# A change to a kernel

A Trainium2 kernel in raw Bass. Each change is traced through the code before it is run; then its result is given, and at the end why.

## The inputs

From the reference program:

~~~python
kernel_name = 'mk_early_fusion_d1_tok_img1024_r4_c20d71'
~~~

The reference program's inputs, by name, type and shape:

~~~text
x: float32 [64, 3, 112, 112]
txt: float32 [64, 32, 256]
L0_tok_W1: float32 [768, 256]
L0_tok_b1: float32 [256]
L0_tok_W2: float32 [256, 256]
L0_tok_b2: float32 [256]
L0_attn_w_attn: float32 [768, 256]
L0_attn_w_proj: float32 [256, 256]
L0_ffn_ln1_w: float32 [256]
L0_ffn_ln1_b: float32 [256]
L0_ffn_ln2_w: float32 [256]
L0_ffn_ln2_b: float32 [256]
L0_ffn_attn_gate_w: float32 [256, 8]
L0_ffn_q_w: float32 [8, 256, 128]
L0_ffn_q_b: float32 [8, 128]
L0_ffn_k_w: float32 [256, 128]
L0_ffn_k_b: float32 [128]
L0_ffn_v_w: float32 [256, 128]
L0_ffn_v_b: float32 [128]
L0_ffn_o_w: float32 [8, 128, 256]
L0_ffn_o_b: float32 [8, 256]
L0_ffn_rel_table: float32 [129, 128]
L0_ffn_ff_gate_w: float32 [256, 16]
L0_ffn_ff_w1: float32 [16, 256, 128]
L0_ffn_ff_b1: float32 [16, 128]
L0_ffn_ff_w2: float32 [16, 128, 256]
L0_ffn_ff_b2: float32 [16, 256]
~~~

## The kernel

This version passes the check below. Parts that the changes do not touch are left out, as marked.

~~~python
from contextlib import ExitStack
from itertools import islice
import concourse.bass as bass
from concourse import mybir
F32 = mybir.dt.float32
BF16 = mybir.dt.bfloat16
ALU = mybir.AluOpType
ACT = mybir.ActivationFunctionType
AX = mybir.AxisListType
NSEQ, NPATCH, NTEXT = 64, 49, 32
T = NPATCH + NTEXT
D = 256
DC = D // 128
PATCH = 3 * 16 * 16
PC = PATCH // 128
NB = 4
G = NSEQ // NB
GT = NB * T
GP = NB * NPATCH
NT = 3
TT = GT // NT
# ... lines 22 to 26 left out
RW = 2 * T - 1
KW = T + RW
# ... lines 29 to 35 stand in the diff
        self.sem, self.per = handle, per
    def at(self, g, n):
        return g * self.per + n
def build(nc, A, out):
    ctx = ExitStack()
    with ctx:
        def sb(name, shape, dt=F32):
            return ctx.enter_context(nc.sbuf_tensor(name, shape, dt))
        def bank(name):
            return ctx.enter_context(nc.psum_tensor(name, [128, 512], F32))
        def signal(name, per=1):
            return Signal(ctx.enter_context(nc.semaphore(name)), per)
        tok_w1 = sb("tok_w1", [128, PC, D])
        tok_w2 = sb("tok_w2", [128, DC, D])
# ... lines 50 to 52 left out
        wqkv = sb("wqkv", [128, DC, 3 * D])
        wproj = sb("wproj", [128, DC, D])
        ln1 = sb("ln1", [128, 2, DC])
        ln2 = sb("ln2", [128, 2, DC])
# ... lines 57 to 63 left out
        moa_ow = sb("moa_ow", [128, EA, D])
        moa_ob = sb("moa_ob", [EA, D])
        rel = sb("rel", [128, NREL])
        ff_gw = sb("ff_gw", [128, DC, EF])
        ff_w1 = sb("ff_w1", [128, DC, EF, FH])
        ff_b1 = sb("ff_b1", [128, EF])
        ff_w2 = sb("ff_w2", [128, EF, D])
        ff_b2 = sb("ff_b2", [3 * EF, D])
        ident = sb("ident", [128, 128])
# ... lines 73 to 76 left out
        neg_half = sb("neg_half", [TT, NT])
        xT = sb("xT", [128, PC, GP])
        tanh_t = sb("tanh_t", [128, DC, GP])
        pre_t = sb("pre_t", [128, DC, GP])
        h1T = tanh_t
        hT = sb("hT", [128, DC, NB, T])
        h_res = sb("h_res", [TT, NT, D])
        pad = sb("pad", [TT, 1])
        stats = sb("stats", [TT, NT, 6])
        meanvar = sb("meanvar", [TT, NT, 2])
# ... lines 87 to 92 stand in the diff
        s1max = sb("s1max", [T, 2, NH])
        p1T = sb("p1T", [T, NH, T])
        y_rec = sb("y_rec", [T, NH])
        yT = sb("yT", [128, DC, GT])
        src = sb("src", [TT, NT, D])
        qeT = sb("qeT", [128, EA, GT])
# ... lines 99 to 102 left out
        lg = sb("lg", [TT, NT * EF])
        one1 = sb("one1", [TT, NT * EF])
        one2 = sb("one2", [TT, NT * EF])
        tmp = sb("tmp", [TT, NT * EF])
        lg2 = sb("lg2", [TT, NT * EF])
# ... lines 108 to 116 left out
        gates1T = sb("gates1T", [EA, GT])
# ... lines 118 to 125 left out
        moa_x = sb("moa_x", [TT, NT, D])
# ... lines 127 to 129 left out
        gparts = sb("gparts", [TT, NT, 3, EF])
        y1 = ctxT[0:T].rearrange("p e t -> p (e t)")[:, 0:NB * D].rearrange("p (b d) -> p b d", b=NB)
        sel32 = sr[0:3 * EF].rearrange("p b e t -> p (b e t)")[:, 0:EF * FH]
        base = sb("base", [TT, NT, D])
        xn2T = sb("xn2T", [128, DC, GT])
        g2T = sb("g2T", [3 * EF, GT])
        g2Tb = sb("g2Tb", [3 * EF, GT], BF16)
# ... lines 137 to 140 left out
        pa = [bank(f"pa{i}") for i in range(4)]
        p_up = bank("p_up")
        p_gate = bank("p_gate")
        p_acc = [bank(f"p_acc{i}") for i in range(2)]
# ... lines 145 to 158 left out
        qk_ps = signal("qk_ps", 4)
# ... lines 160 to 177 left out
        g2T_ps = signal("g2T_ps")
# ... lines 179 to 183 left out
        nT_act = signal("nT_act", 2)
# ... lines 185 to 199 left out
        g2T_act = signal("g2T_act")
        relu_act = signal("relu_act", EF)
        acc_act = signal("acc_act", DC)
        a_step = signal("a_step", 0)
# ... lines 204 to 210 stand in the diff
        res_dve = signal("res_dve", 2)
        v2_dve = signal("v2_dve")
        lg_dve = signal("lg_dve", 2)
# ... lines 214 to 219 left out
        moa_dve = signal("moa_dve", 2)
        gparts_dve = signal("gparts_dve")
        hid_dve = signal("hid_dve", EF)
        out_dve = signal("out_dve", 2)
# ... lines 224 to 228 left out
        EARLY = [(tok_w1, "tok_w1"), (tok_w2, "tok_w2"), (tok_b1, "tok_b1"), (tok_b2, "tok_b2"), (ident, "ident"),
                 (wqkv, "wqkv"), (parity, "parity"), (alibi, "alibi"), (wproj, "wproj")]
        LATE = [(ln1, "ln1"), (ln2, "ln2"), (moa_gw, "moa_gw"), (moa_qw, "moa_qw"), (moa_qb, "moa_qb"),
                (moa_kw, "moa_kw"), (moa_kb, "moa_kb"), (moa_vw, "moa_vw"), (moa_ow, "moa_ow"),
                (moa_ob, "moa_ob"), (rel, "rel"), (rank, "rank"), (ff_gw, "ff_gw"), (ff_w1, "ff_w1"),
# ... lines 234 to 242 left out
        def _(sp):
# ... lines 244 to 249 left out
            sp.dma_start(hT[:, 0, :, NPATCH:T], A["txt"][0, :, 0]).then_inc(txt_in.sem, 16)
            sp.dma_start(hT[:, 1, :, NPATCH:T], A["txt"][0, :, 1]).then_inc(txt_in.sem, 16)
# ... lines 252 to 256 left out
            def body(g, do_b, do_next):
                if do_next:
# ... lines 259 to 261 left out
                    for c in range(DC):
                        sp.dma_start(hT[:, c, :, NPATCH:T], A["txt"][g + 1, :, c]).then_inc(txt_in.sem, 16)
# ... lines 264 to 272 left out
            sp.wait_ge(out_free.sem, 16 * (G + 1))
            sp.wait_ge(rel_out.sem, 16 * NB * G)
# ... lines 275 to 284 stand in the diff
                pe.wait_ge(x_in.sem, x_in.at(g, 16))
                for m in range(DC):
                    for c in range(PC):
                        last = mm(pa[m][:, 0:GP], tok_w1[:, c, m * 128:(m + 1) * 128], xT[:, c, :],
                                  start=(c == 0), stop=(c == PC - 1))
                    last.then_inc(u_ps.sem, 1)
            def embeddings(g):
# ... lines 292 to 298 stand in the diff
                pe.wait_ge(txt_in.sem, txt_in.at(g, 16 * DC))
                pe.wait_ge(hT_act.sem, hT_act.at(g, DC))
                flat = hT[:, :, :, :].rearrange("p c b t -> p c (b t)")
                for t in range(NT):
                    for m in range(DC):
                        last = nc.tensor.transpose(pa[t // 2][0:TT, (t % 2) * D + m * 128:(t % 2) * D + (m + 1) * 128],
                                                   flat[:, m, t * TT:(t + 1) * TT], ident[:, :])
# ... lines 306 to 321 stand in the diff
                        last = mm(pa[b][0:T, 0:D], nT[:, c, b * T:(b + 1) * T], wqkv[:, c, 2 * D:3 * D],
                                  start=(c == 0), stop=(c == DC - 1))
                    last.then_inc(v_ps.sem, 1)
            def body(g, do_b, do_next):
                left = iter(UNITS if do_b else [])
                gb = g - 1
                def fill(n):
                    nonlocal left, gb
                    for kind, e in islice(left, n):
                        if kind == "up":
                            if e == 0:
                                pe.wait_ge(xn2T_act.sem, xn2T_act.at(gb, 2))
                                pe.wait_ge(g2T_act.sem, g2T_act.at(gb, 1))
                            if e:
                                pe.wait_ge(hid_dve.sem, hid_dve.at(gb, e))
                            mm(p_gate[:, 0:GT], sel[:, e, :], g2Tb[:, :], start=True, stop=True)
                            if e:
                                pe.wait_ge(relu_act.sem, relu_act.at(gb, e))
                            for c in range(DC):
                                last = mm(p_up[:, 0:GT], ff_w1[:, c, e, :], xn2T[:, c, :],
                                          start=(c == 0), stop=(c == DC - 1))
                            last.then_inc(up_ps.sem, 1)
                        else:
                            pe.wait_ge(hid_dve.sem, hid_dve.at(gb, e + 1))
                            for m in range(DC):
                                mm(p_acc[m][:, 0:GT], ff_w2[:, e, m * 128:(m + 1) * 128], hid[:, e % 2, :],
                                   start=(e == 0), stop=False)
                            if e == EF - 1:
# ... lines 350 to 355 stand in the diff
                    pe.wait_ge(acc_act.sem, acc_act.at(gb, DC))
                    for t in range(NT):
                        dst = (p_up, p_up, p_gate)[t][0:TT, (t % 2) * D:(t % 2 + 1) * D]
                        for m in range(DC):
                            last = nc.tensor.transpose(dst[:, m * 128:(m + 1) * 128],
                                                       moeT[:, m, t * TT:(t + 1) * TT], ident[:, :])
                        if t:
                            last.then_inc(out_ps.sem, 1)
                def s1_scores(b):
# ... lines 365 to 370 left out
                    for i in range(HR):
                        for r in range(4):
                            c, par = i // 2, i % 2
                            rows = slice(32 * r, 32 * r + 32)
                            last = mm(pa[r][0:T, i * T:(i + 1) * T], qT[rows, c, par, b * T:(b + 1) * T],
                                      kT[rows, c, b * T:(b + 1) * T], start=True, stop=True,
                                      tile_position=(32 * r, 0))
                    last.then_inc(s1_ps.sem, 1)
                def p1_transposes(b):
# ... lines 380 to 384 left out
                    for j in range(NH):
                        last = nc.tensor.transpose(pa[j // 6][0:T, (j % 6) * T:(j % 6 + 1) * T],
                                                   s1[:, b % 2, j, :], ident[0:T, 0:T])
                        if j in (5, 11, NH - 1):
                            last.then_inc(p1T_ps.sem, 1)
                def y1_product(b):
                    for j in range(NH):
# ... lines 392 to 397 left out
                        last = mm(pa[3][0:T, head * (HD1 + 1):(head + 1) * (HD1 + 1)], p1T[:, j, :],
                                  v_aug[:, b, head, :], start=True, stop=True)
# ... lines 400 to 419 stand in the diff
                        last = nc.tensor.transpose(pa[m][:, b * T:(b + 1) * T], y1[:, b, m * 128:(m + 1) * 128],
                                                   ident[0:T, 0:T])
                    last.then_inc(yT_ps.sem, 1)
                fill(1)
                pe.wait_ge(yT_act.sem, yT_act.at(g, DC))
                for t in range(NT):
                    for c in range(DC):
                        last = mm(pa[2 + t // 2][0:TT, (t % 2) * D:(t % 2 + 1) * D], yT[:, c, t * TT:(t + 1) * TT],
# ... lines 428 to 436 stand in the diff
                if not do_b:
                    pe.wait_ge(w_late.sem, W_LATE)
                    pe.wait_ge(const_done.sem, 2)
                for b in range(NB):
                    for c in range(DC):
                        last = mm(pa[0][0:T, b * EA:(b + 1) * EA], nT[:, c, b * T:(b + 1) * T], moa_gw[:, c, :],
                                  start=(c == 0), stop=(c == DC - 1))
                last.then_inc(lg1_ps.sem, 1)
                for c in range(DC):
                    last = mm(pa[1][:, 0:GT], moa_kw[:, c, :], nT[:, c, :], start=(c == 0), stop=(c == DC - 1))
                last.then_inc(k2_ps.sem, 1)
                for b in range(NB):
                    for c in range(DC):
                        last = mm(pa[2][0:T, b * HD:(b + 1) * HD], nT[:, c, b * T:(b + 1) * T], moa_vw[:, c, :],
                                  start=(c == 0), stop=(c == DC - 1))
                last.then_inc(v2_ps.sem, 1)
                for e in range(EA):
                    i = (e + 3) % 4
                    if e == 1:
                        pe.wait_ge(lg_dve.sem, lg_dve.at(g, 1))
# ... lines 457 to 479 left out
                def p2_transposes(b):
                    pe.wait_ge(p2_pool.sem, p2_pool.at(g, b + 1))
                    for i in range(2):
                        if b == 0:
                            pe.wait_ge(sr_act.sem, sr_act.at(g, 2 * (NB - 1) + i + 1))
                        for j in range(4):
                            last = nc.tensor.transpose(pa[i][0:T, j * T:(j + 1) * T], sr[:, b, 4 * i + j, 0:T],
                                                       ident[0:T, 0:T])
                        last.then_inc(p2T_ps.sem, 1)
                def ctx_product(b):
                    for i in range(2):
# ... lines 491 to 497 left out
                        mm(pa[2 + i][:, 0:4 * T], v2[:, b, :],
# ... lines 499 to 502 left out
                fill(3)
                for b in range(NB):
                    fill(1)
                    p2_transposes(b)
                    fill(1)
# ... lines 508 to 510 left out
                for b in range(NB):
                    last = mm(pa[1][0:EA, b * T:(b + 1) * T], gates1[:, b, :], ident[0:T, 0:T], start=True, stop=True)
                last.then_inc(g1T_ps.sem, 1)
# ... lines 514 to 555 stand in the diff
            patches(0)
# ... lines 557 to 563 stand in the diff
            A_ = nc.scalar.activation
            def hidden(g):
                for m in range(DC):
                    act.wait_ge(u_ps.sem, u_ps.at(g, m + 1))
                    A_(tanh_t[:, m, :], pa[m][:, 0:GP], ACT.Tanh, bias=tok_b1h[:, m:m + 1], scale=0.5)
                    A_(pre_t[:, m, :], pa[m][:, 0:GP], ACT.Identity, bias=tok_b1[:, m:m + 1]).then_inc(u_act.sem, 1)
# ... lines 570 to 584 stand in the diff
                    else:
                        last = A_(kT[:, i - 2, :], pa[i][:, 0:GT], ACT.Copy)
                    last.then_inc(qk_act.sem, 1)
            def values(g):
                for n, b in enumerate((2, 3, 0, 1)):
                    act.wait_ge(v_ps.sem, v_ps.at(g, n + 1))
                    A_(v_aug[:, b, :, 0:HD1], pa[b][0:T, 0:D].rearrange("p (h d) -> p h d", h=NH),
                       ACT.Copy).then_inc(v_act.sem, 1)
            def body(g, do_b, do_next):
                left = iter(UNITS if do_b else [])
                gb = g - 1
                def fill(n):
                    nonlocal left, gb
                    for kind, e in islice(left, n):
                        if kind == "up":
                            act.wait_ge(up_ps.sem, up_ps.at(gb, e + 1))
                            A_(relu_t[:, e % 2, :], p_up[:, 0:GT], ACT.Relu, bias=ff_b1[:, e:e + 1]).then_inc(relu_act.sem, 1)
                def b_end():
                    if do_b:
                        for m in range(DC):
                            act.wait_ge(acc_ps.sem, acc_ps.at(gb, m + 1))
                            A_(moeT[:, m, :], p_acc[m][:, 0:GT], ACT.Copy).then_inc(acc_act.sem, 1)
                def store():
                    if do_b:
                        act.wait_ge(out_dve.sem, out_dve.at(gb, 2))
                        act.dma_start(out[gb], out_t[:, :, :]).then_inc(out_free.sem, 16)
                def s1_soft(b):
                    act.wait_ge(s1_sub.sem, s1_sub.at(g, b + 1))
                    A_(s1[:, b % 2], s1[:, b % 2], ACT.Exp).then_inc(s1_exp.sem, 1)
                def p1_out(b):
                    for i in range(3):
                        act.wait_ge(p1T_ps.sem, p1T_ps.at(g, 3 * b + i + 1))
                        n = (6, 6, NH - 12)[i]
                        A_(p1T[:, 6 * i:6 * i + n, :], pa[i][0:T, 0:n * T].rearrange("p (h t) -> p h t", h=n),
# ... lines 619 to 641 stand in the diff
                        act.wait_ge(w_late.sem, W_LATE)
                    A_(nT[:, m, :], pa[m][:, 0:GT], ACT.Identity, scale=ln1[:, 0, m:m + 1],
                       bias=ln1[:, 1, m:m + 1]).then_inc(xnT_act.sem, 1)
                fill(1)
                act.wait_ge(k2_ps.sem, k2_ps.at(g, 1))
                A_(krel[:, :, 0:T], pa[1][:, 0:GT].rearrange("p (b t) -> p b t", b=NB), ACT.Identity,
                   bias=moa_kb[:, 0:1]).then_inc(k2_act.sem, 1)
                for e in range(EA):
                    act.wait_ge(qe_ps.sem, qe_ps.at(g, e + 1))
                    A_(qeT[:, e, :], pa[(e + 3) % 4][:, 0:GT], ACT.Identity, scale=HD ** -0.5,
                       bias=moa_qb[:, e:e + 1]).then_inc(qe_act.sem, 1)
                def s2_out(b):
                    for i in range(2):
                        act.wait_ge(sr_ps.sem, sr_ps.at(g, 4 * b + i + 1))
                        A_(sr[:, b, 2 * i:2 * i + 2, :],
                           pa[i][0:T, 0:2 * KW].rearrange("p (e k) -> p e k", e=2), ACT.Copy).then_inc(sr_act.sem, 1)
                def s2_soft(b):
                    act.wait_ge(s2_sub.sem, s2_sub.at(g, b + 1))
                    A_(sr[:, b, :, 0:T], sr[:, b, :, 0:T], ACT.Exp).then_inc(s2_exp.sem, 1)
                def p2_out(b):
                    for i in range(2):
                        act.wait_ge(p2T_ps.sem, p2T_ps.at(g, 2 * b + i + 1))
                        A_(p2T[:, 4 * i:4 * i + 4, :], pa[i][0:T, 0:4 * T].rearrange("p (e t) -> p e t", e=4),
                           ACT.Copy).then_inc(p2T_act.sem, 1)
                def ctx_out(b):
                    act.wait_ge(ctx_ps.sem, ctx_ps.at(g, 2 * b + 1))
                    A_(ctxT[:, 0:4, b * T:(b + 1) * T], pa[2][:, 0:4 * T].rearrange("p (e t) -> p e t", e=4),
                       ACT.Copy).then_inc(ctx_act.sem, 1)
                s2_out(0)
                act.wait_ge(gdiff_dve.sem, gdiff_dve.at(g, 1))
                A_(gexp[0:T, 0:NB], gdiff[0:T, 0:NB], ACT.Exp).then_inc(gexp_act.sem, 1)
# ... lines 673 to 675 left out
                fill(3)
                for b in range(NB):
                    fill(1)
# ... lines 679 to 681 left out
                    fill(1)
                    ctx_out(b)
                act.wait_ge(g1T_ps.sem, g1T_ps.at(g, 1))
# ... lines 685 to 703 stand in the diff
                    values(g + 1)
                else:
                    gb = g
                    left = iter(UNITS)
                    gates2_out()
                    fill(2 * EF)
                    b_end()
                    store()
            act.wait_ge(w_early.sem, W_EARLY)
            act.wait_ge(const_done.sem, 1)
# ... lines 714 to 720 stand in the diff
        def _(pool):
            nc.gpsimd.memset(neg_half[:, :], -0.5).then_inc(pool_const.sem, 1)
            nc.gpsimd.memset(v_aug[:, :, :, HD1:HD1 + 1], 1.0).then_inc(pool_const.sem, 1)
            def power(g, n):
                pool.wait_ge(var_dve.sem, var_dve.at(g, n))
                nc.gpsimd.tensor_tensor(rstd[:, :], vareps[:, :], neg_half[:, :], ALU.pow).then_inc(rstd_pool.sem, 1)
            def body(g, do_b, do_next):
# ... lines 728 to 732 left out
                power(g, 2)
                power(g, 3)
                def s2_sum(b):
                    pool.wait_ge(relb_in[b].sem, relb_in[b].at(g, 16))
                    nc.gpsimd.tensor_tensor(sr[:, b, :, 0:T], sr[:, b, :, 0:T], relb[:, b],
                                            ALU.add).then_inc(s2_add.sem, 1)
# ... lines 739 to 750 left out
                for b in range(1, NB):
                    s2_sum(b)
# ... lines 753 to 761 stand in the diff
        @block.vector
        def _(dve):
# ... lines 764 to 766 left out
            steps = [0]
            def step(g, ins):
# ... lines 769 to 775 stand in the diff
                V.memset(pad[:, :], 0.0)
                for t in range(NT):
# ... lines 778 to 783 stand in the diff
                                           ALU.subtract, ALU.mult)
                if done is None:
                    step(g, last)
                else:
                    last.then_inc(done.sem, 1)
            def hidden(g):
                for m in range(DC):
                    dve.wait_ge(u_act.sem, u_act.at(g, m + 1))
                    V.scalar_tensor_tensor(h1T[:, m, :], tanh_t[:, m, :], 1.0, pre_t[:, m, :], ALU.add,
# ... lines 793 to 801 stand in the diff
                gb = g - 1
                def fill(n):
                    nonlocal left, gb
                    for kind, e in islice(left, n):
                        if kind == "up":
                            dve.wait_ge(relu_act.sem, relu_act.at(gb, e + 1))
                            V.tensor_tensor(hid[:, e % 2, :], relu_t[:, e % 2, :], p_gate[:, 0:GT],
                                            ALU.mult).then_inc(hid_dve.sem, 1)
                def b_end():
                    if do_b:
                        dve.wait_ge(out_ps.sem, out_ps.at(gb, 1))
                        dve.wait_ge(out_free.sem, out_free.at(gb, 16))
                        V.tensor_tensor(out_t[:, 0:2, :], base[:, 0:2, :], p_up[0:TT, :].rearrange("p (t d) -> p t d", t=2),
                                        ALU.add).then_inc(out_dve.sem, 1)
                        dve.wait_ge(out_ps.sem, out_ps.at(gb, 2))
                        V.tensor_tensor(out_t[:, 2, :], base[:, 2, :], p_gate[0:TT, 0:D], ALU.add).then_inc(out_dve.sem, 1)
                def two_best(P, n, E, k):
# ... lines 819 to 823 left out
                    for logits, top, one in ((lg, top1, one1), (lg2, top2, one2)):
                        step(g, V.tensor_reduce(top[0:P, 0:n], v(logits), AX.X, ALU.max))
                        step(g, V.tensor_tensor(v(tmp), v(logits), wide(top), ALU.is_equal))
                        step(g, V.tensor_tensor(v(tmp), v(tmp), ranks, ALU.mult))
# ... lines 828 to 834 left out
                def gate_values(P, n, E, k, target, done):
# ... lines 836 to 840 left out
                    step(g, V.tensor_scalar(gone[0:P, 0:n], gexp[0:P, 0:n], 1.0, None, ALU.add))
                    step(g, V.reciprocal(g1[0:P, 0:n], gone[0:P, 0:n]))
                    V.tensor_tensor(g2[0:P, 0:n], g1[0:P, 0:n], gexp[0:P, 0:n], ALU.mult)
                    step(g, V.tensor_tensor(v(one1), v(one1), wide(g1), ALU.mult))
                    step(g, V.tensor_tensor(v(one2), v(one2), wide(g2), ALU.mult))
                    last = V.tensor_tensor(target, v(one1), v(one2), ALU.add)
                    if done is None:
                        step(g, last)
                    else:
                        last.then_inc(done.sem, 1)
                def s1_bias(b):
                    dve.wait_ge(s1_ps.sem, s1_ps.at(g, b + 1))
                    if b >= 2 or do_b:
                        dve.wait_ge(p1T_ps.sem, p1T_ps.at(g, 3 * (b - 1)))
                    for r in range(4):
                        last = V.tensor_tensor(s1[:, b % 2, HR * r:HR * r + HR, :],
                                               pa[r][0:T, 0:HR * T].rearrange("p (h t) -> p h t", h=HR),
                                               alibi[:, HR * r * T:HR * (r + 1) * T].rearrange("p (h t) -> p h t", h=HR),
                                               ALU.add)
# ... lines 860 to 862 left out
                def y1_out(b):
                    dve.wait_ge(y1_ps.sem, y1_ps.at(g, b + 1))
                    y = pa[3][0:T, 0:NH * (HD1 + 1)].rearrange("p (h d) -> p h d", h=NH)
                    step(g, V.reciprocal(y_rec[:, :], y[:, :, HD1]))
# ... lines 867 to 879 stand in the diff
                    V.tensor_scalar(moa_qb[:, :], moa_qb[:, :], HD ** -0.5, None, ALU.mult)
                    for b in range(NB):
                        V.tensor_copy(krel[:, b, T + T - 1 - MAXP:T + T + MAXP], rel[:, :])
                        V.tensor_copy(krel[:, b, T:T + T - 1 - MAXP], rel[:, 0:1].broadcast_to((128, T - 1 - MAXP)))
# ... lines 884 to 893 stand in the diff
                    dve.wait_ge(out_free.sem, out_free.at(gb, 16))
# ... lines 895 to 901 stand in the diff
                dve.wait_ge(v2_ps.sem, v2_ps.at(g, 1))
                V.tensor_tensor(v2[:, :, :], pa[2][0:T, :].rearrange("p (b d) -> p b d", b=NB),
                                moa_vb[:, :].unsqueeze(1).broadcast_to((T, NB, HD)), ALU.add).then_inc(v2_dve.sem, 1)
                dve.wait_ge(lg_dve.sem, lg_dve.at(g, 1))
# ... lines 906 to 914 left out
                def s2_factor(b):
                    dve.wait_ge(s2_exp.sem, s2_exp.at(g, b + 1))
                    step(g, V.tensor_reduce(s2sum[:, b, :], sr[:, b, :, 0:T], AX.X, ALU.add))
                    step(g, V.reciprocal(s2rec[:, b, :], s2sum[:, b, :]))
# ... lines 919 to 932 left out
                fill(3)
                for b in range(NB):
                    fill(1)
                    if b + 1 < NB:
                        s2_factor(b + 1)
                    if b + 2 < NB:
# ... lines 939 to 965 stand in the diff
                step(g, V.tensor_copy(ghi[:, :, :], gates2[:, :, :]))
                V.tensor_copy(gparts[:, :, 0, :], ghi[:, :, :])
                step(g, V.tensor_tensor(gates2[:, :, :], gates2[:, :, :], ghi[:, :, :], ALU.subtract))
                step(g, V.tensor_copy(gmid[:, :, :], gates2[:, :, :]))
                V.tensor_copy(gparts[:, :, 1, :], gmid[:, :, :])
                V.tensor_tensor(gparts[:, :, 2, :], gates2[:, :, :], gmid[:, :, :],
                                ALU.subtract).then_inc(gparts_dve.sem, 1)
                if do_next:
                    assert steps[0] == FIRST_STEPS + BODY_STEPS, steps[0]
                else:
                    gb = g
                    left = iter(UNITS)
                    fill(2 * EF)
                    b_end()
# ... lines 980 to 986 stand in the diff
           L0_ffn_ln1_b, L0_ffn_ln2_w, L0_ffn_ln2_b, L0_ffn_attn_gate_w, L0_ffn_q_w, L0_ffn_q_b, L0_ffn_k_w,
           L0_ffn_k_b, L0_ffn_v_w, L0_ffn_v_b, L0_ffn_o_w, L0_ffn_o_b, L0_ffn_rel_table, L0_ffn_ff_gate_w,
# ... lines 989 to 992 left out
    def rows(a, *shape):
# ... lines 994 to 996 left out
    patches = np.asarray(x).reshape(NSEQ, 3, 7, 16, 7, 16).transpose(0, 2, 4, 1, 3, 5).reshape(G, GP, PC, 128)
    text = np.asarray(txt).reshape(G, NB, NTEXT, DC, 128)
    arrays = {
        "x": patches.transpose(0, 3, 2, 1),
        "txt": text.transpose(0, 4, 3, 1, 2),
        "tok_w1": rows(L0_tok_W1), "tok_w2": rows(L0_tok_W2),
        "tok_b1": rows(L0_tok_b1), "tok_b2": rows(L0_tok_b2),
        "wqkv": rows(np.asarray(L0_attn_w_attn).T), "wproj": rows(np.asarray(L0_attn_w_proj).T),
        "ln1": np.stack([rows(L0_ffn_ln1_w), rows(L0_ffn_ln1_b)], 1),
        "ln2": np.stack([rows(L0_ffn_ln2_w), rows(L0_ffn_ln2_b)], 1),
        "moa_gw": rows(L0_ffn_attn_gate_w),
        "moa_qw": np.asarray(L0_ffn_q_w).reshape(EA, DC, 128, HD).transpose(2, 1, 0, 3),
        "moa_qb": np.asarray(L0_ffn_q_b).T,
        "moa_kw": rows(L0_ffn_k_w), "moa_kb": np.asarray(L0_ffn_k_b).reshape(HD, 1),
        "moa_vw": rows(L0_ffn_v_w), "moa_vb": np.asarray(L0_ffn_v_b).reshape(1, HD),
# ... lines 1012 to 1040 left out
~~~

## The check

Each version is built for the chip and then run in the instruction-level simulator with its race detector on. The run must end, and the outputs must be finite and agree with the reference within bounds. A version can fail by a data race, a semaphore race, a deadlock, NaN or inf, wrong values, a read of memory that it has not written, or a refusal by the build. The simulator fills memory that was never written with NaN and refuses most reads of bytes that still belong to an earlier tile.

## Change 1, to the kernel above

~~~diff
--- before.py
+++ after.py
@@ -29,7 +29,7 @@
 EF, FH = 16, 128
 EPS = 1e-5
 BIG = 1e30
-FIRST_STEPS, BODY_STEPS = 2, 56
+FIRST_STEPS, BODY_STEPS = 2, 55
 UNITS = [("up", 0)] + [u for e in range(1, EF) for u in (("up", e), ("down", e - 1))] + [("down", EF - 1)]
 class Signal:
     def __init__(self, handle, per):
@@ -87,6 +87,8 @@
         vareps = sb("vareps", [TT, NT])
         rstd = sb("rstd", [TT, NT])
         normed = sb("normed", [TT, NT, D])
+        h_new = sb("h_new", [TT, NT, D])
+        normed1 = sb("normed1", [TT, NT, D])
         nT = sb("nT", [128, DC, GT])
         v_aug = sb("v_aug", [T, NB, NH, HD1 + 1])
         s1 = sb("s1", [T, 2, NH, T])
@@ -204,7 +206,8 @@
         h1_dve = signal("h1_dve", DC)
         hres_dve = signal("hres_dve", 2)
         var_dve = signal("var_dve", 4)
-        norm_dve = signal("norm_dve", 3)
+        norm1_dve = signal("norm1_dve")
+        norm_dve = signal("norm_dve", 2)
         s1_max = signal("s1_max", NB)
         s1_add = signal("s1_add", NB)
         y1_dve = signal("y1_dve", NB)
@@ -275,10 +278,10 @@
         @block.tensor
         def _(pe):
             mm = nc.tensor.matmul
-            def transpose_tiles(source, rows):
+            def transpose_tiles(source, banks):
                 for m in range(DC):
                     for t in range(NT):
-                        last = nc.tensor.transpose(pa[rows + m][:, t * TT:(t + 1) * TT],
+                        last = nc.tensor.transpose(banks[m][:, t * TT:(t + 1) * TT],
                                                    source[:, t, m * 128:(m + 1) * 128], ident[0:TT, 0:TT])
                     yield last
             def patches(g):
@@ -292,7 +295,7 @@
                 pe.wait_ge(h1_dve.sem, h1_dve.at(g, DC))
                 for m in range(DC):
                     for c in range(DC):
-                        last = mm(pa[2 + m][:, 0:GP], tok_w2[:, c, m * 128:(m + 1) * 128], h1T[:, c, :],
+                        last = mm(pa[m][:, 0:GP], tok_w2[:, c, m * 128:(m + 1) * 128], h1T[:, c, :],
                                   start=(c == 0), stop=(c == DC - 1))
                     last.then_inc(emb_ps.sem, 1)
             def token_major(g):
@@ -306,16 +309,16 @@
                     if t:
                         last.then_inc(htok_ps.sem, 1)
             def normed_tokens(g):
-                pe.wait_ge(norm_dve.sem, norm_dve.at(g, 1))
-                for last in transpose_tiles(normed, 0):
+                pe.wait_ge(norm1_dve.sem, norm1_dve.at(g, 1))
+                for last in transpose_tiles(normed1, pa[0:2]):
                     last.then_inc(nT_ps.sem, 1)
-            def queries_keys_values(g):
-                pe.wait_ge(nT_act.sem, nT_act.at(g, 2))
-                for i in (2, 3, 0, 1):
+            def queries_keys(g, chunks):
+                for i in chunks:
                     for c in range(DC):
                         last = mm(pa[i][:, 0:GT], wqkv[:, c, i * 128:(i + 1) * 128], nT[:, c, :],
                                   start=(c == 0), stop=(c == DC - 1))
                     last.then_inc(qk_ps.sem, 1)
+            def values(g):
                 for n, b in enumerate((2, 3, 0, 1)):
                     pe.wait_ge(qk_act.sem, qk_act.at(g, n + 1))
                     for c in range(DC):
@@ -350,6 +353,12 @@
                                 for m in range(DC):
                                     mm(p_acc[m][:, 0:GT], ff_b2[:, m * 128:(m + 1) * 128], g2T[:, :],
                                        start=False, stop=True).then_inc(acc_ps.sem, 1)
+                def gates_transposed(gb):
+                    pe.wait_ge(gparts_dve.sem, gparts_dve.at(gb, 1))
+                    for t in range(NT):
+                        last = mm(p_acc[1][0:3 * EF, t * TT:(t + 1) * TT], gparts[:, t].rearrange("p k e -> p (k e)"),
+                                  ident[0:TT, 0:TT], start=True, stop=True)
+                    last.then_inc(g2T_ps.sem, 1)
                 def b_end():
                     if not do_b:
                         return
@@ -400,20 +409,17 @@
                     last.then_inc(y1_ps.sem, 1)
                 s1_scores(0)
                 if do_b:
-                    pe.wait_ge(gparts_dve.sem, gparts_dve.at(gb, 1))
-                    for t in range(NT):
-                        last = mm(p_up[0:3 * EF, t * TT:(t + 1) * TT], gparts[:, t].rearrange("p k e -> p (k e)"),
-                                  ident[0:TT, 0:TT], start=True, stop=True)
-                    last.then_inc(g2T_ps.sem, 1)
+                    gates_transposed(gb)
+                fill(1)
                 s1_scores(1)
-                for b in range(NB):
-                    fill(1)
+                fill(1)
+                for b in range(NB):
                     p1_transposes(b)
                     fill(1)
                     y1_product(b)
                     if b + 2 < NB:
                         s1_scores(b + 2)
-                fill(1)
+                    fill(1)
                 pe.wait_ge(y1_dve.sem, y1_dve.at(g, NB))
                 for m in range(DC):
                     for b in range(NB):
@@ -428,9 +434,9 @@
                                   wproj[:, c, :], start=(c == 0), stop=(c == DC - 1))
                     if t:
                         last.then_inc(proj_ps.sem, 1)
-                fill(8)
-                pe.wait_ge(norm_dve.sem, norm_dve.at(g, 2))
-                for last in transpose_tiles(normed, 0):
+                fill(7)
+                pe.wait_ge(norm_dve.sem, norm_dve.at(g, 1))
+                for last in transpose_tiles(normed, pa[0:2]):
                     last.then_inc(xnT_ps.sem, 1)
                 fill(1)
                 pe.wait_ge(xnT_act.sem, xnT_act.at(g, 2))
@@ -514,42 +520,48 @@
                 pe.wait_ge(ctx_act.sem, ctx_act.at(g, NB))
                 pe.wait_ge(ctx_dve.sem, ctx_dve.at(g, NB))
                 pe.wait_ge(g1T_act.sem, g1T_act.at(g, 1))
-                for t in range(NT):
+                if do_next:
+                    patches(g + 1)
+                def moa_output(t):
                     dst = pa[2 + t // 2][0:TT, (t % 2) * D:(t % 2 + 1) * D]
                     for e in range(EA):
                         mm(dst, ctxT[:, e, t * TT:(t + 1) * TT], moa_ow[:, e, :], start=(e == 0), stop=False)
                     last = mm(dst, gates1T[:, t * TT:(t + 1) * TT], moa_ob[:, :], start=False, stop=True)
                     if t:
                         last.then_inc(moa_ps.sem, 1)
-                if do_next:
-                    patches(g + 1)
+                moa_output(0)
+                if do_next:
+                    embeddings(g + 1)
+                moa_output(1)
+                if do_next:
+                    token_major(g + 1)
+                moa_output(2)
                 fill(2 * EF)
-                if do_next:
-                    embeddings(g + 1)
                 b_end()
                 if do_next:
-                    token_major(g + 1)
-                pe.wait_ge(norm_dve.sem, norm_dve.at(g, 3))
-                for last in transpose_tiles(normed, 2):
+                    normed_tokens(g + 1)
+                    pe.wait_ge(moa_dve.sem, moa_dve.at(g, 2))
+                    pe.wait_ge(nT_act.sem, nT_act.at(g + 1, 2))
+                    queries_keys(g + 1, (2, 3))
+                pe.wait_ge(norm_dve.sem, norm_dve.at(g, 2))
+                if do_b:
+                    pe.wait_ge(out_dve.sem, out_dve.at(gb, 2))
+                for last in transpose_tiles(normed, (p_up, p_gate)):
                     last.then_inc(xn2T_ps.sem, 1)
+                if do_next:
+                    queries_keys(g + 1, (0, 1))
                 pe.wait_ge(xn2T_act.sem, xn2T_act.at(g, 2))
                 for t in range(NT):
                     for c in range(DC):
-                        last = mm(pa[2][0:TT, t * EF:(t + 1) * EF], xn2T[:, c, t * TT:(t + 1) * TT], ff_gw[:, c, :],
+                        last = mm(p_acc[0][0:TT, t * EF:(t + 1) * EF], xn2T[:, c, t * TT:(t + 1) * TT], ff_gw[:, c, :],
                                   start=(c == 0), stop=(c == DC - 1))
                 last.then_inc(lg2_ps.sem, 1)
                 if do_next:
-                    normed_tokens(g + 1)
-                    pe.wait_ge(lg_dve.sem, lg_dve.at(g, 2))
-                    queries_keys_values(g + 1)
+                    values(g + 1)
                 else:
                     gb = g
                     left = iter(UNITS)
-                    pe.wait_ge(gparts_dve.sem, gparts_dve.at(gb, 1))
-                    for t in range(NT):
-                        last = mm(p_up[0:3 * EF, t * TT:(t + 1) * TT], gparts[:, t].rearrange("p k e -> p (k e)"),
-                                  ident[0:TT, 0:TT], start=True, stop=True)
-                    last.then_inc(g2T_ps.sem, 1)
+                    gates_transposed(gb)
                     fill(2 * EF)
                     b_end()
             pe.wait_ge(w_early.sem, W_EARLY)
@@ -557,7 +569,9 @@
             embeddings(0)
             token_major(0)
             normed_tokens(0)
-            queries_keys_values(0)
+            pe.wait_ge(nT_act.sem, nT_act.at(0, 2))
+            queries_keys(0, (2, 3, 0, 1))
+            values(0)
             loop(pe, body)
         @block.scalar
         def _(act):
@@ -570,15 +584,15 @@
             def embedded(g):
                 for m in range(DC):
                     act.wait_ge(emb_ps.sem, emb_ps.at(g, m + 1))
-                    A_(hT[:, m, :, 0:NPATCH], pa[2 + m][:, 0:GP].rearrange("p (b t) -> p b t", b=NB), ACT.Identity,
+                    A_(hT[:, m, :, 0:NPATCH], pa[m][:, 0:GP].rearrange("p (b t) -> p b t", b=NB), ACT.Identity,
                        bias=tok_b2[:, m:m + 1], scale=0.5).then_inc(hT_act.sem, 1)
             def normed_tokens(g):
                 for m in range(DC):
                     act.wait_ge(nT_ps.sem, nT_ps.at(g, m + 1))
                     A_(nT[:, m, :], pa[m][:, 0:GT], ACT.Copy).then_inc(nT_act.sem, 1)
-            def queries_keys(g):
-                for n, i in enumerate((2, 3, 0, 1)):
-                    act.wait_ge(qk_ps.sem, qk_ps.at(g, n + 1))
+            def queries_keys(g, first, chunks):
+                for n, i in enumerate(chunks):
+                    act.wait_ge(qk_ps.sem, qk_ps.at(g, first + n))
                     if i < 2:
                         for par in range(2):
                             last = A_(qT[:, i, par, :], pa[i][:, 0:GT], ACT.Copy, scale=parity[:, par:par + 1])
@@ -619,23 +633,24 @@
                            ACT.Copy).then_inc(p1T_act.sem, 1)
                 def gates2_out():
                     act.wait_ge(g2T_ps.sem, g2T_ps.at(gb, 1))
-                    A_(g2T[:, :], p_up[0:3 * EF, 0:GT], ACT.Copy)
-                    A_(g2Tb[:, :], p_up[0:3 * EF, 0:GT], ACT.Copy).then_inc(g2T_act.sem, 1)
+                    A_(g2T[:, :], p_acc[1][0:3 * EF, 0:GT], ACT.Copy)
+                    A_(g2Tb[:, :], p_acc[1][0:3 * EF, 0:GT], ACT.Copy).then_inc(g2T_act.sem, 1)
                 if do_b:
                     gates2_out()
                 s1_soft(0)
-                for b in range(NB):
-                    fill(1)
+                fill(1)
+                fill(1)
+                for b in range(NB):
                     p1_out(b)
+                    fill(1)
                     if b + 1 < NB:
                         s1_soft(b + 1)
                     fill(1)
-                fill(1)
                 for m in range(DC):
                     act.wait_ge(yT_ps.sem, yT_ps.at(g, m + 1))
                     A_(yT[:, m, :], pa[m][:, 0:GT], ACT.Copy).then_inc(yT_act.sem, 1)
                 fill(1)
-                fill(8)
+                fill(7)
                 for m in range(DC):
                     act.wait_ge(xnT_ps.sem, xnT_ps.at(g, m + 1))
                     if not do_b:
@@ -685,19 +700,19 @@
                 A_(gates1T[:, :], pa[1][0:EA, 0:GT], ACT.Copy).then_inc(g1T_act.sem, 1)
                 if do_next:
                     hidden(g + 1)
+                    embedded(g + 1)
                 fill(2 * EF)
                 b_end()
                 if do_next:
-                    embedded(g + 1)
+                    normed_tokens(g + 1)
+                    queries_keys(g + 1, 1, (2, 3))
                 for m in range(DC):
                     act.wait_ge(xn2T_ps.sem, xn2T_ps.at(g, m + 1))
-                    A_(xn2T[:, m, :], pa[2 + m][:, 0:GT], ACT.Identity, scale=ln2[:, 0, m:m + 1],
+                    A_(xn2T[:, m, :], (p_up, p_gate)[m][:, 0:GT], ACT.Identity, scale=ln2[:, 0, m:m + 1],
                        bias=ln2[:, 1, m:m + 1]).then_inc(xn2T_act.sem, 1)
-                if do_next:
-                    normed_tokens(g + 1)
                 store()
                 if do_next:
-                    queries_keys(g + 1)
+                    queries_keys(g + 1, 3, (0, 1))
                 act.wait_ge(gdiff_dve.sem, gdiff_dve.at(g, 2))
                 A_(gexp[:, 0:NT], gdiff[:, 0:NT], ACT.Exp).then_inc(gexp_act.sem, 1)
                 if do_next:
@@ -714,7 +729,7 @@
             hidden(0)
             embedded(0)
             normed_tokens(0)
-            queries_keys(0)
+            queries_keys(0, 1, (2, 3, 0, 1))
             values(0)
             loop(act, body)
         @block.gpsimd
@@ -753,9 +768,9 @@
                     p2_scale(b - 1)
                     s2_less_max(b)
                 p2_scale(NB - 1)
-                power(g, 4)
-                if do_next:
-                    power(g + 1, 1)
+                if do_next:
+                    power(g, 4)
+                power(g, 5 if do_next else 4)
             pool.wait_ge(pool_const.sem, 2)
             power(0, 1)
             loop(pool, body)
@@ -769,7 +784,7 @@
                 steps[0] += 1
                 ins.then_inc(a_step.sem, 1)
                 dve.wait_ge(a_step.sem, g * BODY_STEPS + steps[0])
-            def normalise(g, source, target, n, done):
+            def normalise(g, source, target, n, done, meanwhile=None):
                 for t in range(NT):
                     last = V.bn_stats(stats[:, t, :], source[:, t, :])
                 step(g, last)
@@ -778,6 +793,8 @@
                     last = V.bn_aggr(meanvar[:, t, :], stats[:, t, :])
                 step(g, last)
                 V.tensor_scalar(vareps[:, :], meanvar[:, :, 1], EPS, None, ALU.add).then_inc(var_dve.sem, 1)
+                if meanwhile:
+                    meanwhile()
                 dve.wait_ge(rstd_pool.sem, rstd_pool.at(g, n))
                 for t in range(NT):
                     last = V.tensor_scalar(target[:, t, :], source[:, t, :], meanvar[:, t, 0:1], rstd[:, t:t + 1],
@@ -793,9 +810,9 @@
                                            ALU.mult).then_inc(h1_dve.sem, 1)
             def tokens(g):
                 dve.wait_ge(htok_ps.sem, htok_ps.at(g, 1))
-                V.tensor_copy(h_res[:, 0:2, :], pa[0][0:TT, :].rearrange("p (t d) -> p t d", t=2)).then_inc(hres_dve.sem, 1)
+                V.tensor_copy(h_new[:, 0:2, :], pa[0][0:TT, :].rearrange("p (t d) -> p t d", t=2)).then_inc(hres_dve.sem, 1)
                 dve.wait_ge(htok_ps.sem, htok_ps.at(g, 2))
-                V.tensor_copy(h_res[:, 2, :], pa[1][0:TT, 0:D]).then_inc(hres_dve.sem, 1)
+                V.tensor_copy(h_new[:, 2, :], pa[1][0:TT, 0:D]).then_inc(hres_dve.sem, 1)
             def body(g, do_b, do_next):
                 steps[0] = FIRST_STEPS
                 left = iter(UNITS if do_b else [])
@@ -867,13 +884,15 @@
                     V.tensor_tensor(y1[:, b, :].rearrange("p (h d) -> p h d", h=NH), y[:, :, 0:HD1],
                                     y_rec[:, :].unsqueeze(2).broadcast_to((T, NH, HD1)), ALU.mult).then_inc(y1_dve.sem, 1)
                 s1_bias(0)
+                fill(1)
                 s1_bias(1)
-                for b in range(NB):
-                    fill(2)
+                fill(1)
+                for b in range(NB):
+                    fill(1)
                     y1_out(b)
                     if b + 2 < NB:
                         s1_bias(b + 2)
-                fill(1)
+                    fill(1)
                 fill(1)
                 if not do_b:
                     dve.wait_ge(w_late.sem, W_LATE)
@@ -884,10 +903,10 @@
                         V.tensor_copy(krel[:, b, T + T + MAXP:KW], rel[:, NREL - 1:NREL].broadcast_to((128, T - 1 - MAXP)))
                     V.tensor_copy(sel[:, :, :].rearrange("p e f -> p (e f)"), sel32[:, :]).then_inc(const_done.sem, 1)
                 dve.wait_ge(proj_ps.sem, proj_ps.at(g, 1))
-                V.tensor_tensor(h_res[:, 0:2, :], h_res[:, 0:2, :], pa[2][0:TT, :].rearrange("p (t d) -> p t d", t=2),
+                V.tensor_tensor(h_res[:, 0:2, :], h_new[:, 0:2, :], pa[2][0:TT, :].rearrange("p (t d) -> p t d", t=2),
                                 ALU.add).then_inc(res_dve.sem, 1)
                 dve.wait_ge(proj_ps.sem, proj_ps.at(g, 2))
-                V.tensor_tensor(h_res[:, 2, :], h_res[:, 2, :], pa[3][0:TT, 0:D], ALU.add).then_inc(res_dve.sem, 1)
+                V.tensor_tensor(h_res[:, 2, :], h_new[:, 2, :], pa[3][0:TT, 0:D], ALU.add).then_inc(res_dve.sem, 1)
                 dve.wait_ge(res_dve.sem, res_dve.at(g, 2))
                 fill(1)
                 if do_b:
@@ -895,7 +914,7 @@
                 normalise(g, h_res, src, 2, None)
                 fill(3)
                 normalise(g, src, normed, 3, norm_dve)
-                fill(4)
+                fill(3)
                 fill(1)
                 dve.wait_ge(lg1_ps.sem, lg1_ps.at(g, 1))
                 V.tensor_copy(lg[0:T, 0:NB * EA], pa[0][0:T, 0:NB * EA]).then_inc(lg_dve.sem, 1)
@@ -939,27 +958,25 @@
                         s2_top(b + 2)
                     fill(1)
                     ctx_out(b)
+                if do_next:
+                    hidden(g + 1)
                 dve.wait_ge(moa_ps.sem, moa_ps.at(g, 1))
                 V.tensor_tensor(moa_x[:, 0:2, :], src[:, 0:2, :], pa[2][0:TT, :].rearrange("p (t d) -> p t d", t=2),
                                 ALU.add).then_inc(moa_dve.sem, 1)
+                if do_next:
+                    tokens(g + 1)
+                    dve.wait_ge(hres_dve.sem, hres_dve.at(g + 1, 2))
+                    normalise(g, h_new, normed1, 4, norm1_dve)
                 dve.wait_ge(moa_ps.sem, moa_ps.at(g, 2))
                 V.tensor_tensor(moa_x[:, 2, :], src[:, 2, :], pa[3][0:TT, 0:D], ALU.add).then_inc(moa_dve.sem, 1)
-                if do_next:
-                    hidden(g + 1)
                 dve.wait_ge(moa_dve.sem, moa_dve.at(g, 2))
                 fill(2 * EF)
-                normalise(g, moa_x, normed, 4, norm_dve)
-                b_end()
+                normalise(g, moa_x, normed, 5 if do_next else 4, norm_dve, meanwhile=b_end)
                 if do_b:
                     dve.wait_ge(out_dve.sem, out_dve.at(gb, 2))
-                step(g, V.tensor_tensor(base[:, :, :], h_res[:, :, :], moa_x[:, :, :], ALU.add))
-                if do_next:
-                    tokens(g + 1)
+                V.tensor_tensor(base[:, :, :], h_res[:, :, :], moa_x[:, :, :], ALU.add)
                 dve.wait_ge(lg2_ps.sem, lg2_ps.at(g, 1))
-                V.tensor_copy(lg[:, 0:NT * EF], pa[2][0:TT, 0:NT * EF]).then_inc(lg_dve.sem, 1)
-                if do_next:
-                    dve.wait_ge(hres_dve.sem, hres_dve.at(g + 1, 2))
-                    normalise(g, h_res, normed, 5, norm_dve)
+                V.tensor_copy(lg[:, 0:NT * EF], p_acc[0][0:TT, 0:NT * EF]).then_inc(lg_dve.sem, 1)
                 dve.wait_ge(lg_dve.sem, lg_dve.at(g, 2))
                 two_best(TT, NT, EF, 2)
                 gate_values(TT, NT, EF, 2, gates2[:, :, :], None)
@@ -980,7 +997,7 @@
             hidden(0)
             tokens(0)
             dve.wait_ge(hres_dve.sem, hres_dve.at(0, 2))
-            normalise(0, h_res, normed, 1, norm_dve)
+            normalise(0, h_new, normed1, 1, norm1_dve)
             assert steps[0] == FIRST_STEPS
             loop(dve, body)
 def kernel(x, txt, L0_tok_W1, L0_tok_b1, L0_tok_W2, L0_tok_b2, L0_attn_w_attn, L0_attn_w_proj, L0_ffn_ln1_w,
~~~

### Trace

1. Hunks in order.
- `BODY_STEPS` 56→55.
- New SBUF `h_new`, `normed1`, each [108, 3, 256] F32.
- `norm_dve` per 3→2; new `norm1_dve`, per 1.
- PE: `transpose_tiles` takes banks; embeddings move from pa[2+m] to pa[m]; Q/K split from V; `gates_transposed` targets p_acc[1]; fills spread differently; patches, embeddings and token_major of g+1 interleave with `moa_output`; xn2T goes to p_up/p_gate, lg2 to p_acc[0].
- ACT: the matching reads and order.
- Pool: power(g,4), then power(g,5).
- DVE: `meanwhile`, `h_new`, fills, earlier next-group normalise, unstepped `base`.

2. Step count. The only removed step is `step(g, V.tensor_tensor(base...))`. The next-group normalise still has a `done` signal, so it makes the same steps, and `meanwhile=b_end` makes none. 56-1=55, so the assertion holds.

3. rstd counts. With per 4, group 0 starts at count 1. Body 0 adds n=2,3,4,5, reaching 5 = at(1,1). Body 1 continues at at(1,2)=6. The last body uses 2,3,4, and Pool does `power(g, 5 if do_next else 4)` once. Can Pool overwrite `rstd` for n=5 while normalise 4 reads it? Pool waits for var_dve 5, whose DVE instruction follows that read and two waited steps. `vareps` is rewritten only after `rstd_pool.at(g, 4)`. Both close.

4. Fill counts before the yT/proj section. PE: 1+1, 2 per b, then 1 = 11. ACT: the same 11. DVE: 2+8+1 = 11. Then PE and ACT take 7; DVE takes 1+3+3 = 7. All take one more, giving 19.

5. First trips of the mixed loop. PE: s1(0), gates, up0, s1(1), up1, p1T(0), down0, y1(0), s1(2), up2. ACT does gates2, s1_soft(0), up0, up1, p1_out(0), down0 (nothing), s1_soft(1), up2. DVE does bias(0), up0, bias(1), up1, down0 (nothing), y1_out(0), bias(2), up2.
up1 on PE needs hid 1; DVE makes it before bias(1). s1(1) precedes up1 on PE, so DVE can pass bias(1). up2 needs hid 2, made before y1_out(0). Trip b=1 runs up3 with hid 3, made at the end of DVE's trip 0. Trip b=3 ends with up5; the eleventh unit is down4, needing hid 5, made in trip 2. No cycle appears in the printed waits. The waits inside `s1_scores` and `p1_transposes` are partly left out.

6. p_acc[1]. Could the gate transpose overwrite an accumulator still being read? PE's previous b_end waits for `acc_act.at(gb, DC)`, so both reads finished. Down0 starts only after up0, which waits for `g2T_act`; ACT has read the gates by then. Its `start=True` resets the bank's accumulation bits, as the Trainium skill's PSUM page requires.

7. p_acc[0]. lg2 is written after that same acc_act wait and read by DVE with `lg_dve`. Down0 waits for hid 1, a later DVE instruction. For the final group, `fill(2 * EF)` carries the same wait. Closed.

8. p_up/p_gate. PE writes xn2T after `out_dve.at(gb, 2)`, so DVE's output reads are over. The next up0 waits for `xn2T_act.at(gb, 2)` before either p_gate or p_up is written. Body 0 skips the out_dve wait, and no printed use of these banks comes before. Output [128,108] at three offsets spans 324 columns, inside one bank.

9. pa[0]/pa[1] in the tail. Patches follow waits on ctx_act and g1T_act. Embeddings wait for h1_dve, which depends on u_act for each chunk, raised after both ACT reads. token_major waits for hT_act, raised by ACT's read of each embedding bank. The nT transposes wait for norm1_dve, after DVE's copies and `hres_dve.at(g + 1, 2)`. Q chunks 0,1 wait for nT_act. Each reuse is ordered.

10. pa[2]/pa[3]. `moa_output(0)` and (1) fill halves of pa[2]. The second start clears bits, but group 0 is already complete, so nothing accumulates onto it again. DVE reads only after moa_ps 1; output 2 goes to pa[3]. K chunks 2,3 wait for `moa_dve.at(g, 2)`. values(g+1) waits for qk_act 1,2,3,4 for banks 2,3,0,1, matching ACT's order with `first` 1 then 3.

11. Tail as a cycle. DVE hidden(g+1) precedes its moa wait, so PE embeddings pass. ACT embedded precedes its fill, so token_major passes; output 1 is already issued. DVE tokens and norm1 then pass, followed by output 2 and the remaining fills. PE b_end gets acc_act and posts out_ps. PE normed_tokens needs norm1_dve, already posted; ACT answers after its b_end. DVE's second normalise calls b_end, needing out_ps, posted before PE waits on norm_dve. PE issues chunks 2,3 before waiting for norm_dve 2, and ACT consumes them before xn2T. store() follows out_dve. No cycle is found.

12. New buffers and reuse. `h_new` is written in full by `tokens` (columns 0:2 and 2) before any read, also in the prologue; `h_res` is first written as `h_new` plus projection. The residual for g+1 does not destroy h_res needed by `base`. PE's reads of normed1 precede s1 scores, which DVE has seen before rewriting it. In the tail, nT is overwritten by ACT only after nT_ps, posted after PE's last older nT read.

13. Unstepped `base`. Does the next b_end read it before it lands? The Trainium skill warns that a same-engine DVE read after write needs a semaphore, and that ACT/DVE queues are strict FIFO. Many later DVE instructions, starting with `lg_dve` 2, raise semaphores that DVE waits on before the next b_end, in the last group as well. The hazard closes.

14. Space. The two tensors add 6144 bytes per partition. Several allocations and aliases are left out, so no total can be formed. SP's refill waits and some aliases are also left out; these stay residual risks, space chief among them.

15. No fault follows from the printed lines. The riskiest new access is xn2T landing in p_up/p_gate beside the previous group's output, closed by `pe.wait_ge(out_dve.sem, out_dve.at(gb, 2))`. The forecast is a pass, with a build refusal over space as the main alternative.

Verdict before the run: it passes the check (chance of passing: 75 in 100).

### Result

The version passed the check.

## Why change 1 passed

A near version deadlocked:

~~~text
DeadlockException: Deadlock detected!
simulate(): machine quiescent with 20 timeline(s) still parked — deadlock:
  core 0 I-202: parked on SemWait { wait: SyncWait { sync_type: semaphore, id: 111, ant_name: Some("out_free"), wait_mode: sem_ge_imm, wait_value: Some(272), wait_reg: None }, receive_overhead_ns: 0 }
  core 0 I-2107: parked on SemWait { wait: SyncWait { sync_type: semaphore, id: 165, ant_name: Some("norm_dve"), wait_mode: sem_ge_imm, wait_value: Some(32), wait_reg: None }, receive_overhead_ns: 12 }
[cut]
~~~

From that version to this one:

~~~diff
--- before.py
+++ after.py
@@ -771,5 +771,5 @@
                 if do_next:
                     power(g, 4)
-                power(g, 5)
+                power(g, 5 if do_next else 4)
             pool.wait_ge(pool_const.sem, 2)
             power(0, 1)
@@ -972,5 +972,5 @@
                 dve.wait_ge(moa_dve.sem, moa_dve.at(g, 2))
                 fill(2 * EF)
-                normalise(g, moa_x, normed, 5, norm_dve, meanwhile=b_end)
+                normalise(g, moa_x, normed, 5 if do_next else 4, norm_dve, meanwhile=b_end)
                 if do_b:
                     dve.wait_ge(out_dve.sem, out_dve.at(gb, 2))
~~~

The easiest place to break is the last group, which has no next group and so one normalise fewer. `var_dve` has per 4. The prologue gives 1 and each of groups 0 to 14 adds 4, reaching 61; group 15 adds three, reaching 64. Its last Pool call must wait for `var_dve.at(15, 4)` = 64. `power(g, 5 if do_next else 4)` asks exactly that, and DVE's `5 if do_next else 4` asks for the matching `rstd_pool` count.

The near version used 5 on both sides. Pool then skipped `power(g, 4)` and wanted `var_dve` 65, which nothing posts; DVE waited for an rstd that Pool never made. The message fits: `norm_dve` 32 is 15·2+2, PE's `norm_dve.at(g, 2)` in group 15, and `out_free` 272 is 16·17, the wait `16 * (G + 1)`. The Pool and DVE waits are not in the printed part of the message, so that link rests on the counts, which force it.

The rule comes from the code: a wait's target must not exceed the increments made. The rest of the tail holds because PE issues `queries_keys(g + 1, (2, 3))` before its `xn2T_act` wait, and because, in every body with `do_b`, xn2T enters p_up/p_gate only after `out_dve.at(gb, 2)`.

On a chip. No chip run of this version is shown, and a pass in the simulator leaves that open.

The trace in hindsight. The forecast was right. Step 3 decided it: it ran groups 0 and 1 and noted that the last body uses 2, 3, 4 with one Pool call, the very point on which the near version hung. It did not carry the total to 64, but its reading is correct. Steps 4 and 5 recount to 11 fills and then 19, and step 11 orders the tail correctly. The result settles the space doubt of step 14 and the doubts about left-out waits in steps 5 and 14, for this checker. Step 3's use of `rstd_pool` rested on a left-out per value.

To carry over. When a per-group stage moves into the previous group's body, total the semaphore increments for the last group, which has no successor, and compare them with every wait index on both engines.
